# A change to a kernel

A Trainium2 kernel in raw Bass. Each change is traced through the code before it is run; then its result is given, and at the end why.

## The inputs

From the reference program:

~~~python
kernel_name = 'mk_vit_tower_d1_tok_img768_r4_baa32f'
~~~

The reference program's inputs, by name, type and shape:

~~~text
x: float32 [128, 3, 64, 64]
L0_tok_W: float32 [192, 768]
L0_tok_b: float32 [192]
L0_attn_W_attn: float32 [192, 576]
L0_attn_b_attn: float32 [576]
L0_attn_W_proj: float32 [192, 192]
L0_attn_b_proj: float32 [192]
L0_ffn_norm_scale: float32 [192]
L0_ffn_gate_w: float32 [16, 192]
L0_ffn_gate_b: float32 [16]
L0_ffn_mlp1_w: float32 [16, 768, 192]
L0_ffn_mlp1_b: float32 [16, 768]
L0_ffn_mlp2_w: float32 [16, 192, 384]
L0_ffn_mlp2_b: float32 [16, 192]
~~~

## The kernel

This version passes the check below. Parts that the changes do not touch are left out, as marked.

~~~python
import math
from contextlib import ExitStack
import numpy as np
import concourse.bass as bass
from concourse import mybir
ALU = mybir.AluOpType
ACT = mybir.ActivationFunctionType
AX_X = mybir.AxisListType.X
F32 = mybir.dt.float32
BF16 = mybir.dt.bfloat16
I32 = mybir.dt.int32
U32 = mybir.dt.uint32
P = 128
TOKENS = 2048
TILES = TOKENS // P
SEQ = 16
IMGS = P // SEQ
DIM = 192
HALF = DIM // 2
PATCH = 768
PCH = PATCH // P
HEADS, HD = 12, 16
HH = HEADS // 2
EXPERTS, TOPK = 16, 4
# ... lines 25 to 27 left out
LIMIT, ALPHA = 7.0, 1.702
NEG = -1e30
REGION = TOKENS + P
SPARE = EXPERTS * REGION
# ... lines 32 to 39 stand in the diff
V_N = DIM + HD
STAGES = 7
R_STAGES = 3
R_PAIRS = (SLOTS + 1) // 2
REST, LIN = INNER, 2 * INNER
LOADS_E = 7
GLU_B, LIN_B = 3 * INNER, 3 * INNER + ICH
W1_N = 3 * INNER + 2 * ICH
SILU_LIMIT = ALPHA * LIMIT / (1.0 + math.exp(-ALPHA * LIMIT))
# ... lines 49 to 55 stand in the diff
C_N = _at
def shape_constants():
    c = np.zeros((P, C_N), np.float32)
    def put(name, value):
        a, b = C_COLS[name]
        c[:, a:b] = value
    p = np.arange(P)
    inv = (1.0 / np.float32(10000.0) ** (np.arange(0, HD, 2, dtype=np.float32) / np.float32(HD))).astype(np.float32)
    angle = ((p % SEQ).astype(np.float32)[:, None] * inv[None, :]).astype(np.float32)
    put("ident", np.eye(P))
    put("cos", np.repeat(np.cos(angle), 2, axis=1))
    put("sin", np.repeat(np.sin(angle), 2, axis=1) * np.tile([-1.0, 1.0], HD // 2))
    put("head", (p[:, None] // HD) == np.arange(HH)[None, :])
    put("odd", (p[:, None] // SEQ % 2) == np.arange(2)[None, :])
# ... lines 70 to 79 stand in the diff
    put("owed", 16 * ((p[:, None] - 1) // 2))
    return c
def build(nc, x, consts, w_tok, b_tok, w_qkv, b_qkv, w_proj, nscale, w_gate, b_gate,
          w1, b1, w2, b2, out):
    routed = nc.dram_tensor("routed_rows", (SPARE + P, ROW), F32, kind="Internal").ap()
    with ExitStack() as ctx:
        def sb(name, shape, dt=F32):
            return ctx.enter_context(nc.sbuf_tensor(name, shape, dt))
        def bank(name):
            return ctx.enter_context(nc.psum_tensor(name, [P, 512], F32))
        def sem(name):
            return ctx.enter_context(nc.semaphore(name))
        banks = [bank(f"bank{i}") for i in range(8)]
        cst = sb("cst", [P, C_N])
        def const(name, rows=P):
            a, b = C_COLS[name]
            return cst[0:rows, a:b]
        ident = const("ident")
# ... lines 98 to 104 left out
        b1_sb = sb("b1_sb", [2 * ICH * EXPERTS, P])
        btok_bc = sb("btok_bc", [P, DIM])
        nscale_bc = sb("nscale_bc", [P, DIM])
        power = sb("power", [P, 1])
# ... lines 109 to 115 stand in the diff
        x_sb = [sb(f"x_sb{i}", [P, PCH, P]) for i in range(2)]
        stats1, mv1, ve1, rstd1 = sb("stats1", [P, 6]), sb("mv1", [P, 2]), sb("ve1", [P, 1]), sb("rstd1", [P, 1])
        xn = sb("xn", [P, DIM])
        xnT = sb("xnT", [HALF + 1, 2, P])
# ... lines 120 to 137 left out
        packet = [sb(f"packet{i}", [P, ROW]) for i in range(2)]
        tT = sb("tT", [HALF + 1, 2, P])
        top_v, top_i, top_f = sb("top_v", [P, 8]), sb("top_i", [P, 8], U32), sb("top_f", [P, TOPK])
# ... lines 141 to 145 left out
        comb = sb("comb", [P, EXPERTS])
        combT = sb("combT", [EXPERTS, P])
        chosen = sb("chosen", [P, EXPERTS], BF16)
        chosen_before = sb("chosen_before", [P, EXPERTS], BF16)
# ... lines 150 to 162 stand in the diff
        NY = 4
        rows = [wtok_sb[:].rearrange("p c d -> p (c d)")[:, ROW * i:ROW * (i + 1)] for i in range(5)]
        rows += [wproj_sb[:].rearrange("p c d -> p (c d)")[:, ROW * i:ROW * (i + 1)] for i in range(2)]
        rows += [pT[:].rearrange("p h q -> p (h q)")[:, 0:ROW], p_pair[:].rearrange("p h i k -> p (h i k)")[:, 0:ROW]]
        rows += [a[:, 0:ROW] for a in (rope_c, rope_s, qk)]
        rows += [x_sb[i][:, 4:6, :].rearrange("p c t -> p (c t)")[:, 0:ROW] for i in range(2)]
        rows += [k_spread_all[:, i].rearrange("p i a -> p (i a)")[:, INNER:INNER + ROW] for i in range(2)]
# ... lines 170 to 175 stand in the diff
        y_out = [x_sb[b // 2][:, 2 * (b % 2):2 * (b % 2) + 2, :].rearrange("p c t -> p (c t)")[:, 0:DIM]
                 for b in range(NY)]
        ps_e, ps_cT = banks[0][:, 0:DIM], banks[0][0:EXPERTS, 256:256 + P]
        ps_qk = banks[1][:, 0:2 * DIM]
        def turned(b, a, rows=HALF):
            return banks[b][0:rows, a:a + 2 * P].rearrange("p (c t) -> p c t", c=2)
        ps_yT = banks[2][:, 0:YCH * P].rearrange("p (c t) -> p c t", c=YCH)
        ps_r, ps_cnt = banks[2][:, 384:384 + EXPERTS], banks[2][:, 416:416 + EXPERTS]
        ps_qT, ps_b = turned(3, 0), banks[3][:, 256:256 + DIM]
        ps_kT, ps_g = turned(4, 0), banks[4][:, 256:256 + EXPERTS]
# ... lines 186 to 192 stand in the diff
        ps_yo = [banks[6][:, 0:DIM], banks[7][:, 0:DIM]]
        consts_in, wtok_in, wqkv_in, wsmall_in = sem("consts_in"), sem("wtok_in"), sem("wqkv_in"), sem("wsmall_in")
# ... lines 195 to 201 stand in the diff
                 "p_spread_ready pv_done yT_ready proj_done h1_ready stats2_ready mv2_ready "
                 "ve2_ready rstd2_ready x2_ready base_ready ssq_ready msq_ready rms_ready t_row_ready t_turned packed "
                 "tT_ready gated top_v_ready top_i_ready top_f_ready top_d_ready top_e_ready einv_ready top_w_ready "
                 "onehot_ready onehot_w_ready comb_ready weights_ready token_ready chosen_ready ranked comb_turned "
                 "combT_ready b2_done base_full place_ready onehot_r_ready row_f_ready row_i_ready "
# ... lines 207 to 218 stand in the diff
            if not (isinstance(count, int) and count <= 0):
                eng.wait_ge(semaphore, count)
        def rows_out(t, buf):
            return (t - buf) * 8 * TOPK
        def alone(eng):
            eng.nop(nofuse=True)
# ... lines 225 to 228 left out
        def pipeline(eng, stages, tiles, step, unroll, looped=None):
            first = -(-stages // unroll) * unroll
            last = first + ((looped or tiles) - first) // unroll * unroll
# ... lines 232 to 236 left out
            with eng.Fori(first, last - unroll + 1, unroll) as n0:
                for u in range(unroll):
                    step(lambda k: n0 + (u - k), lambda k, back=0: n0 + (u - k + 1 - back), u)
            for n in range(last, tiles + stages - 1):
                written_out(n)
        def owed_to(j, buf):
            if isinstance(j, int):
                return 16 * (j // 2 + 1) if j >= 0 else 0
            return (j - buf % 2) * 8 + 16
        def slots_of(pair, n):
            if pair is None:
# ... lines 248 to 259 stand in the diff
            sp.dma_start(x_sb[0][:], x[0]).then_inc(x_in[0], 16)
            sp.dma_start(wtok_sb[:], w_tok).then_inc(wtok_in, 16)
            sp.dma_start(cst[:], consts).then_inc(consts_in, 16)
            sp.dma_start(btok_bc[:], b_tok.to_broadcast([P, DIM])).then_inc(wsmall_in, 16)
            sp.dma_start(wqkv_sb[0:HALF], w_qkv).then_inc(wqkv_in, 16)
            sp.dma_start(wqkv_sb[HALF:HALF + 1, 1, :], b_qkv).then_inc(wqkv_in, 16)
            sp.dma_start(wproj_sb[:], w_proj).then_inc(wsmall_in, 16)
            sp.dma_start(nscale_bc[:], nscale.to_broadcast([P, DIM])).then_inc(wsmall_in, 16)
            sp.dma_start(wgate_sb[0:HALF], w_gate).then_inc(wsmall_in, 16)
            sp.dma_start(wgate_sb[HALF:HALF + 1, 1, :], b_gate).then_inc(wsmall_in, 16)
            sp.dma_start(b2_sb[:], b2).then_inc(wsmall_in, 16)
            sp.dma_start(b1_sb[:], b1[0].rearrange("e (c p) -> (e c) p", p=P)).then_inc(wsmall_in, 16)
            def load_x(t, buf):
                wait(sp, s["embedded"], t - 1)
                sp.dma_start(x_sb[buf][:], x[bass.ds(t, 1)].rearrange("a p c t -> (a p) c t")
                             ).then_inc(x_in[buf], 16)
            def load_expert(e):
                one = bass.ds(e, 1)
                half, third = P // 2, P - HALF
                for to, col, c, at, rows_n, a, n in (
# ... lines 280 to 282 left out
                    sp.dma_start(w1_sb[to:to + rows_n, one, col:col + n], w1[at:at + rows_n, c, one, a:a + n]
                                 ).then_inc(experts_in, 16)
                sp.dma_start(w2_sb[:, bass.ds(e, 1)], w2[:, bass.ds(e, 1)]).then_inc(experts_in, 16)
            def store_base(t):
                wait(sp, s["base_full"], t + 1)
                sp.dma_start(out[bass.ds(t * P, P), :], base[:, bass.ds(t, 1), :].rearrange("p a d -> p (a d)")
                             ).then_inc(base_out, 16)
# ... lines 290 to 293 left out
                load_expert(t - 1)
            with sp.Fori(8, TILES - 1, 2) as t0:
                for u in range(2):
                    load_x(t0 + u, u)
# ... lines 298 to 313 stand in the diff
            def load_rows(j, buf):
                wait(sp, added[buf % 2], owed_to(j - NX, buf))
                alone(sp)
                at = sp.value_load(table_i[0:1, 1, bass.ds(j, 1)], min_val=0, max_val=SPARE)
                sp.dma_start(rows[buf], routed[bass.ds(at, P), :]).then_inc(rows_in[buf], 16)
            for j in range(NX):
                load_rows(j, j)
            with sp.Fori(NX, SLOTS // NX * NX - NX + 1, NX) as j0:
                for u in range(NX):
                    load_rows(j0 + u, u)
            for j in range(SLOTS // NX * NX, SLOTS):
                load_rows(j, j % NX)
            for i in range(2):
                sp.wait_ge(added[i], 16 * ((SLOTS + 1 - i) // 2))
            sp.wait_ge(base_out, 16 * TILES)
        @block.tensor
        def _(pe):
            mm, turn = nc.tensor.matmul, nc.tensor.transpose
            def bank_free(*owed):
                for name, count in owed:
                    wait(pe, s[name], count)
            def embed(t, buf, loads):
                pe.wait_ge(x_in[buf], loads)
                for c in range(PCH):
                    last = mm(ps_e, x_sb[buf][:, c, :], wtok_sb[:, c, :], start=(c == 0), stop=(c == PCH - 1))
                last.then_inc(s["embedded"], 1)
            def turn_halves(t, dst, src, ready, done):
                pe.wait_ge(s[ready], t + 1)
                for c in range(2):
                    last = turn(dst[:, c, :], src[:, c * HALF:(c + 1) * HALF], ident)
                last.then_inc(s[done], 1)
            def rank(t):
                pe.wait_ge(s["chosen_ready"], t + 1)
                pe.wait_ge(s["chosen_before_ready"], t + 1)
                mm(ps_r, before_bf[:], chosen[:], start=True, stop=False)
                mm(ps_r, ones_bf[:], chosen_before[:], start=False, stop=True).then_inc(s["ranked"], 1)
            def turn_weights(t):
                pe.wait_ge(s["comb_ready"], t + 1)
                turn(ps_cT, comb[:], ident).then_inc(s["comb_turned"], 1)
            def qk_product(t):
                pe.wait_ge(s["xnT_ready"], t + 1)
                mm(ps_qk, xnT[0:HALF, 0, :], wqkv_sb[0:HALF, 0, 0:2 * DIM], start=True, stop=False)
                mm(ps_qk, xnT[:, 1, :], wqkv_sb[:, 1, 0:2 * DIM], start=False, stop=True).then_inc(s["qk_done"], 1)
            def v_product(t):
                mm(ps_v, xnT[0:HALF, 0, :], wqkv_sb[0:HALF, 0, 2 * DIM:], start=True, stop=False)
                mm(ps_v, xnT[:, 1, :], wqkv_sb[:, 1, 2 * DIM:], start=False, stop=True).then_inc(s["v_done"], 1)
            def scores(t):
# ... lines 361 to 363 left out
                for c in range(2):
                    for j in range(PAIRS):
                        a = j * GROUP
                        last = mm(ps_s[a:a + GROUP, c * n:(c + 1) * n], qT[:, c, a:a + GROUP],
                                  k_spread[:, c, j].rearrange("p h i k -> p (h i k)"), start=True, stop=True)
                last.then_inc(s["scores_done"], 1)
            def project(t):
                pe.wait_ge(s["yT_ready"], t + 1)
                for c in range(YCH):
                    last = mm(ps_p, yT[:, c, :], wproj_sb[:, c, :], start=(c == 0), stop=(c == YCH - 1))
                last.then_inc(s["proj_done"], 1)
            def gate(t):
                pe.wait_ge(s["tT_ready"], t + 1)
                mm(ps_g, tT[0:HALF, 0, :], wgate_sb[0:HALF, 0, :], start=True, stop=False)
                mm(ps_g, tT[:, 1, :], wgate_sb[:, 1, :], start=False, stop=True).then_inc(s["gated"], 1)
            def experts_bias(t):
                pe.wait_ge(s["combT_ready"], t + 1)
                mm(ps_b, combT[:], b2_sb[:], start=True, stop=True).then_inc(s["b2_done"], 1)
            def values(t, buf):
                pe.wait_ge(s["p_spread_ready"], t + 1)
                for h in range(HEADS):
                    g, c = h % (P // GROUP), h // (P // GROUP)
                    last = mm(ps_yT[g * GROUP:(g + 1) * GROUP, c, :], v_sb[:, buf, h * HD:(h + 2) * HD],
                              p_spread[:, h, :], start=True, stop=True)
                last.then_inc(s["pv_done"], 1)
            pe.wait_ge(wtok_in, 16)
            def step(tile, seen, n):
                par = n % 2
                if tile(0) is not None:
                    t = tile(0)
                    bank_free(("h0_ready", seen(0, 1)), ("combT_ready", seen(6, 1)))
                    embed(t, par, 16 * (t // 2 + 1) if isinstance(t, int) else (t - par) * 8 + 16)
                if isinstance(tile(0), int) and tile(0) == 0:
# ... lines 397 to 399 left out
                    pe.wait_ge(setup_pool, 3)
                    pe.wait_ge(setup_act, 2)
                    pe.wait_ge(setup_dve, 2)
# ... lines 403 to 405 left out
                if tile(2) is not None:
                    bank_free(("qT_ready", seen(2, 1)), ("base_full", seen(6, 1)))
# ... lines 408 to 413 left out
                if tile(6) is not None:
                    bank_free(("place_ready", seen(6, 1)), ("yT_ready", seen(3, 1)))
                    rank(tile(6))
                    if isinstance(tile(6), int) and tile(6) == TILES - 1:
                        mm(ps_cnt, ones_bf[:], chosen[:], start=True, stop=False)
                        mm(ps_cnt, ones_bf[:], chosen_before[:], start=False, stop=True).then_inc(counted, 1)
# ... lines 420 to 431 left out
                if tile(2) is not None:
                    bank_free(("sc1_ready", seen(2, 1)))
# ... lines 434 to 437 left out
                if tile(6) is not None:
                    bank_free(("base_full", seen(6, 1)), ("qT_ready", seen(2)))
                    experts_bias(tile(6))
                if tile(1) is not None:
# ... lines 442 to 458 stand in the diff
                wait(pe, r["rT_ready"], j - 1)
                for c in range(2):
                    a = c * (DIM - P)
                    last = turn(ps_rT[buf % 2][:, c, :], rows[buf][:, a:a + P], ident)
                last.then_inc(r["rows_turned"], 1)
            def first_layer(j, buf, whole_first):
# ... lines 465 to 470 left out
                def whole(start):
                    for part, dst in enumerate(parts):
                        for c in range(ICH):
                            a = part * LIN + c * P
                            last = mm(dst[:, c * P:(c + 1) * P], w[:, a:a + P], t[:, part, :],
                                      start=(start and c == 0), stop=(not start and c == ICH - 1))
                    return last
                def rest(start):
                    for c in range(ICH):
                        for part, dst in enumerate(parts):
                            k = half * (1 - part)
                            last = mm(dst[:, c * P:(c + 1) * P], w[k:k + half, REST + c * P:REST + (c + 1) * P],
                                      t[k:k + half, 1 - part, :],
                                      start=(start and c == 0), stop=(not start and c == ICH - 1))
                    return last
                order = (whole, rest) if whole_first else (rest, whole)
                order[0](True)
                last = order[1](False)
                last.then_inc(r["first_done"], 1)
            def second_layer(j, buf, expert):
                pe.wait_ge(r["act_ready"], j + 1)
                wait(pe, r["y_out_ready"], j - 1)
                for c in range(ICH):
                    last = mm(ps_yo[buf % 2], act_sb[buf % 4][:, c, :],
                              w2_sb[:, bass.ds(expert, 1), c, :].rearrange("p a f -> p (a f)"),
                              start=(c == 0), stop=(c == ICH - 1))
                last.then_inc(r["experts_done"], 1)
            def expert_of(j):
                return pe.value_load(table_i[0:1, 0, bass.ds(j, 1)], min_val=0, max_val=EXPERTS - 1)
            def r_step(pair, seen, n):
# ... lines 501 to 503 left out
                for j, buf in slots_of(pair(0), n):
                    turn_rows(j, buf, 16 * (j // NX + 1) if isinstance(j, int) else (j - buf) * (16 // NX) + 16)
                for (j, buf), expert in zip(slots_of(pair(2), n - 2), experts):
                    second_layer(j, buf, expert)
            pipeline(pe, R_STAGES, R_PAIRS, r_step, NX // 2, SLOTS // 2)
        @block.scalar
        def _(act):
            def copy(dst, src):
                return nc.scalar.activation(dst, src, ACT.Copy)
            for tile_T in (xnT, tT):
                act.wait_ge(setup_pool, 1)
                copy(tile_T[HALF:HALF + 1, 1, :], ones_bf[HALF:HALF + 1, :]).then_inc(setup_act, 1)
# ... lines 516 to 519 left out
            def spread_keys(t):
                act.wait_ge(s["k_turned"], t + 1)
                wait(act, s["scores_done"], t)
                for h in range(HH):
                    last = nc.scalar.activation(
                        k_spread[:, :, :, h], ps_kT.rearrange("p c (j i k) -> p c j i k", j=PAIRS, i=2),
                        ACT.Copy, scale=const("head", HALF)[:, h:h + 1])
                last.then_inc(s["k_spread_ready"], 1)
            def spread_probs(t):
                act.wait_ge(s["pT_ready"], t + 1)
                wait(act, s["pv_done"], t)
                for j in range(PAIRS):
                    a = j * GROUP
                    last = copy(p_spread[a:a + GROUP, :, a:a + GROUP], pT[a:a + GROUP])
                last.then_inc(s["p_spread_ready"], 1)
            def step(tile, seen, n):
# ... lines 536 to 569 left out
                    nc.scalar.activation(top_e[:], top_d[:], ACT.Exp, accum_out=esum[:]).then_inc(s["top_e_ready"], 1)
                if tile(1) is not None:
                    t = tile(1)
                    act.wait_ge(s["v_done"], t + 1)
# ... lines 574 to 580 stand in the diff
            act.wait_ge(experts_in, 16 * LOADS_E * EXPERTS)
            def gate(j, buf):
                b = buf % 2
                act.wait_ge(r["first_done"], j + 1)
                wait(act, r["act_ready"], j - 1)
                for c in range(ICH):
                    a = c * P
                    last = nc.scalar.activation(gate_act[b][:, a:a + P], ps_glu[b][:, a:a + P], ACT.Silu,
                                                bias=w1_now[b][:, GLU_B + c:GLU_B + c + 1], scale=ALPHA)
                last.then_inc(r["gate_ready"], 1)
            def copy_w1(j, buf, expert):
# ... lines 592 to 594 left out
                copy(w1_now[buf % 2][:], w1_sb[:, bass.ds(expert, 1), :].rearrange("p a f -> p (a f)")
# ... lines 596 to 599 left out
            def note_weight(j, buf, expert):
                wait(act, r["y_out_ready"], j - NX + 1)
                nc.scalar.activation(row_w[:, buf:buf + 1], rows[buf][:, bass.ds(expert + W_AT, 1)], ACT.Copy,
                                     scale=1.0 / ALPHA).then_inc(r["noted"], 1)
            def r_step(pair, seen, n):
                new, old = slots_of(pair(0), n), slots_of(pair(1), n - 1)
                experts = [act.value_load(table_i[0:1, 0, bass.ds(j, 1)], min_val=0, max_val=EXPERTS - 1)
# ... lines 607 to 619 left out
            pipeline(act, R_STAGES, R_PAIRS, r_step, NX // 2, SLOTS // 2)
        @block.vector
        def _(dve):
            V = nc.vector
            V.memset(chosen_before[:], 0.0).then_inc(s["chosen_before_ready"], 1)
            dve.wait_ge(consts_in, 16)
# ... lines 626 to 632 stand in the diff
            phk = [P, HEADS, SEQ]
            def h0_of(t):
                return h0[:, bass.ds(t, 1), :].rearrange("p a d -> p (a d)")
            def embed_add(t):
                dve.wait_ge(s["embedded"], t + 1)
                V.tensor_tensor(h0_of(t), ps_e, btok_bc[:], ALU.add).then_inc(s["h0_ready"], 1)
# ... lines 639 to 646 left out
            def norm(t):
                dve.wait_ge(s["rstd1_ready"], t + 1)
                wait(dve, s["xn_turned"], t)
                V.tensor_scalar(xn[:], h0_of(t), mv1[:, 0:1], rstd1[:], ALU.subtract, ALU.mult
                                ).then_inc(s["xn_ready"], 1)
            def rope_products(t):
                dve.wait_ge(s["qk_done"], t + 1)
                view = ps_qk.rearrange("p (h f u) -> p h f u", h=2 * HEADS, u=2)
                cos = const("cos").unsqueeze(1).to_broadcast([P, 2 * HEADS, HD])
                sin = const("sin").rearrange("p (f u) -> p f u", u=2).unsqueeze(1).to_broadcast(
                    [P, 2 * HEADS, HD // 2, 2])
                V.tensor_tensor(rope_c[:].rearrange("p (h d) -> p h d", d=HD),
                                ps_qk.rearrange("p (h d) -> p h d", d=HD), cos, ALU.mult
                                ).then_inc(s["rope_c_ready"], 1)
                V.tensor_tensor(rope_s[:].rearrange("p (h f u) -> p h f u", h=2 * HEADS, u=2),
                                view[:, :, :, ::-1], sin, ALU.mult).then_inc(s["rope_s_ready"], 1)
            def rope_add(t):
                dve.wait_ge(s["rope_s_ready"], t + 1)
                wait(dve, s["k_turned"], t)
                V.tensor_tensor(qk[:], rope_c[:], rope_s[:], ALU.add).then_inc(s["qk_ready"], 1)
            def score_first(t):
                dve.wait_ge(s["scores_done"], t + 1)
                of_pair = ps_s.rearrange("p (h i k) -> p h i k", h=HEADS, i=2)
                V.scalar_tensor_tensor(half_s[:], of_pair[:, :, 0], const("own")[:, 0:1],
                                       const("causal").unsqueeze(1).to_broadcast(phk), ALU.mult, ALU.add
                                       ).then_inc(s["half_s_ready"], 1)
            def score_second(t):
                of_pair = ps_s.rearrange("p (h i k) -> p h i k", h=HEADS, i=2)
                dve.wait_ge(s["half_s_ready"], t + 1)
                V.scalar_tensor_tensor(sc1[:], of_pair[:, :, 1], const("own")[:, 1:2], half_s[:], ALU.mult, ALU.add
                                       ).then_inc(s["sc1_ready"], 1)
            def score_max(t):
                dve.wait_ge(s["sc1_ready"], t + 1)
                V.tensor_reduce(rmax[:], sc1[:], AX_X, ALU.max).then_inc(s["rmax_ready"], 1)
            def score_minus_max(t):
                dve.wait_ge(s["rmax_ready"], t + 1)
                wait(dve, s["prob_ready"], t)
                V.tensor_tensor(sc2[:], sc1[:], rmax[:].unsqueeze(2).to_broadcast(phk), ALU.subtract
                                ).then_inc(s["sc2_ready"], 1)
            def prob_sum(t):
                dve.wait_ge(s["prob_ready"], t + 1)
                V.tensor_reduce(rsum[:], prob[:], AX_X, ALU.add).then_inc(s["rsum_ready"], 1)
# ... lines 689 to 691 left out
            def prob_inverse_own(t):
                dve.wait_ge(s["rinv_done"], t + 1)
                wait(dve, s["p_pair_ready"], 2 * t)
                V.tensor_tensor(rinv_own[:], rinv[:].unsqueeze(1).to_broadcast([P, 2, HEADS]),
                                const("odd").unsqueeze(2).to_broadcast([P, 2, HEADS]), ALU.mult
# ... lines 697 to 702 left out
            def attn_add(t):
                dve.wait_ge(s["proj_done"], t + 1)
                wait(dve, s["base_ready"], t)
                V.tensor_tensor(h1[:], ps_p, h0_of(t), ALU.add).then_inc(s["h1_ready"], 1)
# ... lines 707 to 714 left out
            def norm2(t):
                dve.wait_ge(s["rstd2_ready"], t + 1)
                wait(dve, s["ssq_ready"], t)
                V.tensor_scalar(x2[:], h1[:], mv2[:, 0:1], rstd2[:], ALU.subtract, ALU.mult
                                ).then_inc(s["x2_ready"], 1)
            def norm3(t, buf):
# ... lines 721 to 724 left out
                V.scalar_tensor_tensor(t_row[buf][:], x2[:], rms[:], nscale_bc[:], ALU.mult, ALU.mult
# ... lines 726 to 730 left out
            def top_index(t):
# ... lines 732 to 735 left out
                V.tensor_scalar(top_d[:], top_v[:, 0:TOPK], top_v[:, 0:1], None, ALU.subtract
# ... lines 737 to 740 left out
            def mark_experts(t):
                dve.wait_ge(s["top_f_ready"], t + 1)
                V.tensor_tensor(onehot[:], const("expert").unsqueeze(1).to_broadcast(pke),
                                top_f[:].unsqueeze(2).to_broadcast(pke), ALU.is_equal
                                ).then_inc(s["onehot_ready"], 1)
            def choose_experts(t):
# ... lines 747 to 750 left out
                with nc.allow_low_precision("counts of zero or one are exact"):
                    V.tensor_reduce(chosen[:], onehot[:].rearrange("p k e -> p e k"), AX_X, ALU.add
                                    ).then_inc(s["chosen_ready"], 1)
            def top_weights(t):
                dve.wait_ge(s["einv_ready"], t + 1)
                V.tensor_scalar(top_w[:], top_e[:], einv[:], None, ALU.mult).then_inc(s["top_w_ready"], 1)
            def weigh_experts(t):
                dve.wait_ge(s["top_w_ready"], t + 1)
                V.tensor_tensor(onehot_w[:], onehot[:], top_w[:].unsqueeze(2).to_broadcast(pke), ALU.mult
                                ).then_inc(s["onehot_w_ready"], 1)
            def combine(t):
                dve.wait_ge(s["onehot_w_ready"], t + 1)
                wait(dve, s["comb_turned"], t)
                V.tensor_reduce(comb[:], onehot_w[:].rearrange("p k e -> p e k"), AX_X, ALU.add
                                ).then_inc(s["comb_ready"], 1)
            def fill_packet(t, buf):
                dve.wait_ge(s["comb_ready"], t + 1)
                wait(dve, scattered[buf], rows_out(t, buf))
                V.tensor_copy(packet[buf][:, W_AT:W_AT + EXPERTS], comb[:]).then_inc(s["weights_ready"], 1)
                V.tensor_copy(packet[buf][:, ID_AT:ID_AT + 1].bitcast(I32), token_i[:, bass.ds(t, 1)]
# ... lines 771 to 776 stand in the diff
            def place_chosen(t):
                dve.wait_ge(s["place_ready"], t + 1)
                V.tensor_tensor(onehot_r[:], onehot[:], place[:].unsqueeze(1).to_broadcast(pke), ALU.mult
                                ).then_inc(s["onehot_r_ready"], 1)
            def place_sum(t):
                dve.wait_ge(s["onehot_r_ready"], t + 1)
                V.tensor_reduce(row_f[:], onehot_r[:], AX_X, ALU.add).then_inc(s["row_f_ready"], 1)
# ... lines 784 to 787 left out
            def add_bias(t):
                dve.wait_ge(s["b2_done"], t + 1)
                dve.wait_ge(s["base_ready"], t + 1)
                bt = base[:, bass.ds(t, 1), :].rearrange("p a d -> p (a d)")
                V.tensor_tensor(bt, bt, ps_b, ALU.add).then_inc(s["base_full"], 1)
            def step(tile, seen, n):
                def at(stage, work, *buf):
                    if tile(stage) is not None:
                        work(tile(stage), *buf)
                par5, par6 = (n - 5) % 2, (n - 6) % 2
                at(3, prob_sum)
                at(6, mark_experts)
                at(6, choose_experts)
                at(6, top_weights)
# ... lines 802 to 810 stand in the diff
                at(0, embed_stats)
                at(6, fill_packet, par6)
                at(4, attn_add)
# ... lines 814 to 825 left out
                at(2, score_first)
                at(2, score_second)
                at(5, top_index)
                at(5, top_float)
# ... lines 830 to 867 stand in the diff
                wait(dve, r["act_ready"], j - 1)
                V.tensor_tensor(lin[b].rearrange("p (c t) -> p c t", c=ICH),
                                ps_lin[b][:, 0:INNER].rearrange("p (c t) -> p c t", c=ICH),
                                w1_now[b][:, LIN_B:LIN_B + ICH].unsqueeze(2).to_broadcast([P, ICH, P]), ALU.add
# ... lines 872 to 875 left out
            def product(j, buf):
# ... lines 877 to 879 left out
                wait(dve, r["experts_done"], j - 3)
                V.scalar_tensor_tensor(act_sb[buf % 4].rearrange("p c t -> p (c t)"), gate_act[b], SILU_LIMIT, lin[b],
                                       ALU.min, ALU.mult).then_inc(r["act_ready"], 1)
            def weigh(j, buf):
# ... lines 884 to 889 stand in the diff
                for at in slots_of(pair(1), n - 1):
                    linear(*at)
                    product(*at)
                for at in slots_of(pair(2), n - 2):
                    weigh(*at)
            pipeline(dve, R_STAGES, R_PAIRS, r_step, NX // 2, SLOTS // 2)
        @block.gpsimd
# ... lines 897 to 903 stand in the diff
            G.memset(v_sb[:, :, DIM + 1:V_N], 0.0)
            G.memset(v_sb[:, :, DIM:DIM + 1], 1.0)
            G.memset(power[:], -0.5)
            G.memset(ones_f[:], 1.0).then_inc(setup_pool, 1)
            pool.wait_ge(setup_pool, 3)
            def inverse_root(t, var, scale, ready, tmp, tmp_ready, dst, free, dst_ready):
                pool.wait_ge(s[ready], t + 1)
                alone(pool)
                G.tensor_scalar(tmp[:], var, scale, EPS, ALU.mult, ALU.add).then_inc(s[tmp_ready], 1)
                pool.wait_ge(s[tmp_ready], t + 1)
                wait(pool, s[free], t)
                G.tensor_tensor(dst[:], tmp[:], power[:], ALU.pow).then_inc(s[dst_ready], 1)
            def scatter(t, buf):
# ... lines 917 to 921 left out
                for k in range(TOPK):
                    G.indirect_dma_start(out=routed, out_offset=bass.IndirectOffsetOnAxis(ap=row_i[buf][:, k:k + 1].bitcast(U32), axis=0),
                                         in_=packet[buf][:], in_offset=None).then_inc(scattered[buf], 16)
            def residual(t):
                pool.wait_ge(s["x2_ready"], t + 1)
                G.tensor_tensor(base[:, bass.ds(t, 1), :].rearrange("p a d -> p (a d)"), h1[:], x2[:], ALU.add
                                ).then_inc(s["base_ready"], 1)
            def normalise(t):
                pool.wait_ge(s["rinv_ready"], t + 1)
                wait(pool, s["pT_ready"], t)
                for i in range(2):
                    G.tensor_tensor(p_pair[:, :, i], prob[:], rinv_own[:, i].unsqueeze(2).to_broadcast(
                        [P, HEADS, SEQ]), ALU.mult).then_inc(s["p_pair_ready"], 1)
            def step(tile, seen, n):
# ... lines 936 to 946 left out
                    inverse_root(tile(4), ssq[:], 1.0 / DIM, "ssq_ready", msq, "msq_ready", rms, "t_row_ready",
                                 "rms_ready")
                    residual(tile(4))
# ... lines 950 to 962 stand in the diff
                    if isinstance(j, int) and j < 3:
                        wait(pool, added[(b - 1) % 2], owed_to(j - 1, b - 1))
                        alone(pool)
                    else:
                        owed = pool.value_load(table_i[0:1, 2, bass.ds(j, 1)], min_val=16, max_val=16 * SLOTS)
# ... lines 968 to 974 stand in the diff
           L0_ffn_norm_scale, L0_ffn_gate_w, L0_ffn_gate_b, L0_ffn_mlp1_w, L0_ffn_mlp1_b, L0_ffn_mlp2_w,
           L0_ffn_mlp2_b):
    import concourse.bacc as bacc
    from concourse.bass_utils import run_bass_kernel_spmd
    def lay(a, *shape):
        return np.ascontiguousarray(a).reshape(shape)
    def halves(w):
        return np.ascontiguousarray(np.asarray(w).reshape(2, HALF, -1).transpose(1, 0, 2))
    x = np.asarray(x)
    side, w = 4, 16
    patches = x.reshape(TILES, IMGS, 3, side, w, side, w).transpose(0, 4, 6, 2, 1, 3, 5)
    patches = patches.reshape(TILES, PCH, P, P).transpose(0, 2, 1, 3)
    w_tok = np.asarray(L0_tok_W).T.reshape(PCH, P, DIM).transpose(1, 0, 2)
    w1 = np.asarray(L0_ffn_mlp1_w).reshape(EXPERTS, INNER, 2, 2, HALF).transpose(4, 3, 0, 2, 1)
    b1 = np.asarray(L0_ffn_mlp1_b).reshape(1, EXPERTS, INNER, 2).transpose(0, 1, 3, 2)
    w2 = np.asarray(L0_ffn_mlp2_w).reshape(EXPERTS, DIM, ICH, P).transpose(3, 0, 2, 1)
    w_proj = np.zeros((P // GROUP, GROUP, YCH, DIM), np.float32)
    w_proj[:, 0:HD] = np.asarray(L0_attn_W_proj).reshape(YCH, P // GROUP, HD, DIM).transpose(1, 2, 0, 3)
    w_proj[-1, HD, -1] = np.asarray(L0_attn_b_proj)
    w_proj = w_proj.reshape(P, YCH, DIM)
    arrays = {
        "patches": lay(patches, TILES, P, PCH, P),
# ... lines 997 to 1003 left out
        "w_gate": halves(np.asarray(L0_ffn_gate_w).T),
# ... lines 1005 to 1011 left out
    args = [nc.dram_tensor(n, a.shape, F32, kind="ExternalInput").ap() for n, a in arrays.items()]
    out = nc.dram_tensor("out_rows", (TOKENS + P, DIM), F32, kind="ExternalOutput").ap()
    build(nc, *args, out)
    result = run_bass_kernel_spmd(nc, [arrays], core_ids=[0])
    return result.results[0]["out_rows"][:TOKENS].reshape(TILES * IMGS, SEQ, DIM)
~~~

## The check

Each version is built for the chip and then run in the instruction-level simulator with its race detector on. The run must end, and the outputs must be finite and agree with the reference within bounds. A version can fail by a data race, a semaphore race, a deadlock, NaN or inf, wrong values, a read of memory that it has not written, or a refusal by the build. The simulator fills memory that was never written with NaN and refuses most reads of bytes that still belong to an earlier tile.

## Change 1, to the kernel above

~~~diff
--- before.py
+++ after.py
@@ -32,8 +32,7 @@
 SLOTS = TOKENS * TOPK // P + EXPERTS - 1
 ROW = 212
 W_AT, ID_AT = DIM, DIM + EXPERTS
-PAD_SPLIT = (0, 8, 14, 16)
-TABLE_STEPS = 16
+TABLE_STEPS = 22
 GROUP = 32
 PAIRS = P // GROUP
 YCH = HEADS // (P // GROUP)
@@ -49,7 +48,7 @@
 C_COLS = {}
 _at = 0
 for _name, _n in (("ident", P), ("cos", HD), ("sin", HD), ("head", HH), ("odd", 2), ("own", 2), ("causal", SEQ),
-                  ("expert", EXPERTS), ("region", EXPERTS), ("grow", EXPERTS), ("tile", 1), ("next", 1), ("pad", 1),
+                  ("expert", EXPERTS), ("region", EXPERTS), ("grow", EXPERTS), ("tile", 1), ("next", 1), ("past", 1), ("row", 1), ("pad", 1),
                   ("before", P), ("token", TILES), ("owed", 1)):
     C_COLS[_name] = (_at, _at + _n)
     _at += _n
@@ -70,10 +69,12 @@
     put("own", ((p[:, None] // SEQ % 2) == np.arange(2)[None, :]) * HD ** -0.5)
     put("causal", np.where(np.arange(SEQ)[None, :] > (p % SEQ)[:, None], NEG, 0.0))
     put("expert", np.arange(EXPERTS)[None, :])
-    put("region", np.arange(EXPERTS)[None, :] * REGION)
+    put("region", np.arange(EXPERTS)[None, :] * REGION + P)
     put("grow", REGION)
     put("tile", SLOTS - 1 - p[:, None])
     put("next", SLOTS - p[:, None])
+    put("past", -P * (SLOTS - 1 - p[:, None]))
+    put("row", P - p[:, None])
     put("pad", TOKENS + p[:, None])
     put("before", p[:, None] < p[None, :])
     put("token", p[:, None] + P * np.arange(TILES)[None, :])
@@ -109,7 +110,7 @@
         ones_bf = sb("ones_bf", [P, P], BF16)
         before_bf = sb("before_bf", [P, P], BF16)
         token_i = sb("token_i", [P, TILES], I32)
-        pad_row = sb("pad_row", [P, ROW])
+        zero_row = sb("zero_row", [P, ROW])
         h0 = sb("h0", [P, TILES, DIM])
         base = h0
         v_sb = sb("v_sb", [P, 2, 2 * DIM])
@@ -150,13 +151,14 @@
         place = sb("place", [P, EXPERTS])
         row_f = sb("row_f", [P, TOPK])
         row_i = [sb(f"row_i{i}", [P, TOPK], I32) for i in range(2)]
-        cnt = sb("cnt", [P, EXPERTS])
+        cnt = sb("cnt", [P, EXPERTS + 1])
         cnt_i, cnt_i2 = sb("cnt_i", [P, EXPERTS], I32), sb("cnt_i2", [P, EXPERTS], I32)
-        fill_i = sb("fill_i", [1, EXPERTS], I32)
         ntile, tend = sb("ntile", [P, EXPERTS]), sb("tend", [P, EXPERTS])
         passed, jump, jumped = sb("passed", [P, EXPERTS]), sb("jump", [P, EXPERTS]), sb("jumped", [P, EXPERTS])
-        of_tile = sb("of_tile", [P, 6])
+        of_tile = sb("of_tile", [P, 10])
         ends_at = sb("ends_at", [P, EXPERTS])
+        fewer, left, lefts = sb("fewer", [P, EXPERTS]), sb("left", [P, EXPERTS]), sb("lefts", [P, EXPERTS])
+        pad_to = sb("pad_to", [P, SLOTS], I32)
         table_i = sb("table_i", [1, 3, SLOTS], I32)
         ones_f = sb("ones_f", [P, EXPERTS])
         NX = 16
@@ -170,6 +172,7 @@
         rT = [sb(f"rT{i}", [P, 2, P]) for i in range(2)]
         w1_now = [sb(f"w1_now{i}", [P, W1_N]) for i in range(2)]
         row_w = sb("row_w", [P, NX])
+        row_to = sb("row_to", [P, 4], I32)
         gate_act = [k_spread_all[:, b].rearrange("p i a -> p (i a)")[:, 0:INNER] for b in range(2)]
         lin = [v_sb[:, b, 0:INNER] for b in range(2)]
         act_sb = [p_spread[:, ICH * b:ICH * (b + 1), :] for b in range(4)]
@@ -186,7 +189,7 @@
         ps_v, ps_p = banks[5][:, 0:DIM], banks[5][:, 256:256 + DIM]
         ps_xT, ps_tT = turned(6, 0), turned(6, 256)
         ps_s = banks[7][:, 0:HEADS * GROUP]
-        ps_tab = banks[3][0:1, 0:3 * SLOTS]
+        ps_tab, ps_valid = banks[7][0:1, 0:3 * SLOTS], banks[7][:, 256:256 + SLOTS]
         ps_b1 = banks[4][:, 0:2 * ICH * EXPERTS]
         ps_glu, ps_lin = [banks[0], banks[1]], [banks[2], banks[3]]
         ps_rT = [turned(4, 0, P), turned(5, 0, P)]
@@ -195,7 +198,7 @@
         x_in = [sem("x_in0"), sem("x_in1")]
         experts_in, base_out, dump_out = sem("experts_in"), sem("base_out"), sem("dump_out")
         b1_turned = sem("b1_turned")
-        setup_pool, setup_dve, setup_act, pad_done = sem("setup_pool"), sem("setup_dve"), sem("setup_act"), sem("pad_done")
+        setup_pool, setup_dve, setup_act = sem("setup_pool"), sem("setup_dve"), sem("setup_act")
         names = ("embedded h0_ready stats1_ready mv1_ready ve1_ready rstd1_ready xn_ready xn_turned xnT_ready "
                  "qk_done v_done rope_c_ready rope_s_ready qk_ready v_ready q_turned k_turned qT_ready k_spread_ready scores_done "
                  "half_s_ready sc1_ready rmax_ready sc2_ready prob_ready rsum_ready rinv_done rinv_ready p_pair_ready pT_ready "
@@ -207,12 +210,11 @@
                  "chosen_before_ready").split()
         s = {n: sem(n) for n in names}
         scattered = [sem("scattered0"), sem("scattered1")]
-        counted, table_step, fill_ready, table_turned, table_ready, spare_out = (
-            sem(n) for n in ("counted", "table_step", "fill_ready", "table_turned", "table_ready", "spare_out"))
-        pads_out = [sem(f"pads_out{i}") for i in range(3)]
+        counted, table_step, table_turned, pad_to_ready, table_ready, heads_out = (
+            sem(n) for n in ("counted", "table_step", "table_turned", "pad_to_ready", "table_ready", "heads_out"))
         rows_in = [sem(f"rows_in{i}") for i in range(NX)]
         r_names = ("rows_turned rT_ready w1_ready noted first_done gate_ready lin_ready clip_ready act_ready "
-                   "experts_done y_out_ready").split()
+                   "experts_done row_to_ready y_out_ready").split()
         r = {n: sem("r_" + n) for n in r_names}
         added = [sem("r_added0"), sem("r_added1")]
         def wait(eng, semaphore, count):
@@ -248,12 +250,6 @@
                 return []
             whole = not isinstance(pair, int) or 2 * pair + 1 < SLOTS
             return [(2 * pair + i, (2 * n + i) % NX) for i in range(2 if whole else 1)]
-        def pad_regions(eng, i):
-            eng.wait_ge(fill_ready, 1)
-            with eng.Fori(PAD_SPLIT[i], PAD_SPLIT[i + 1] - 1, 2) as e0:
-                for u in range(2):
-                    at = eng.value_load(fill_i[0:1, bass.ds(e0 + u, 1)], min_val=0, max_val=SPARE - P)
-                    eng.dma_start(routed[bass.ds(at, P), :], pad_row[:]).then_inc(pads_out[i], 16)
         block = ctx.enter_context(nc.Block())
         @block.sync
         def _(sp):
@@ -298,16 +294,13 @@
                     load_expert(t0 + (u - 1))
                     store_base(t0 + (u - 8))
             load_expert(TILES - 1)
-            sp.wait_ge(pad_done, 1)
-            sp.dma_start(routed[SPARE:SPARE + P, :], pad_row[:]).then_inc(spare_out, 16)
-            sp.dma_start(out[TOKENS:TOKENS + P, :], pad_row[:, 0:DIM]).then_inc(dump_out, 16)
-            with sp.Fori(TILES - 8, TILES - 1) as t:
+            sp.wait_ge(setup_pool, 3)
+            sp.dma_start(out[TOKENS:TOKENS + P, :], zero_row[:, 0:DIM]).then_inc(dump_out, 16)
+            for e in range(EXPERTS + 1):
+                sp.dma_start(routed[e * REGION:e * REGION + P, :], zero_row[:]).then_inc(heads_out, 16)
+            with sp.Fori(TILES - 8, TILES) as t:
                 store_base(t)
-            pad_regions(sp, 0)
-            store_base(TILES - 1)
-            sp.wait_ge(spare_out, 16)
-            for i in range(3):
-                sp.wait_ge(pads_out[i], 16 * (PAD_SPLIT[i + 1] - PAD_SPLIT[i]))
+            sp.wait_ge(heads_out, 16 * (EXPERTS + 1))
             for buf in range(2):
                 sp.wait_ge(scattered[buf], 16 * TOPK * TILES // 2)
             sp.wait_ge(table_ready, 1)
@@ -442,17 +435,19 @@
                     bank_free(("v_ready", seen(1, 1)), ("h1_ready", seen(4)))
                     v_product(tile(1))
             unrolled(STAGES, TILES, step)
-            pe.wait_ge(s["base_full"], TILES)
+            pe.wait_ge(s["sc1_ready"], TILES)
             pe.wait_ge(table_step, TABLE_STEPS)
             for i in range(3):
-                last = mm(ps_tab[:, i * SLOTS:(i + 1) * SLOTS], of_tile[0:SLOTS, i:i + 1], ident[0:SLOTS, 0:SLOTS],
-                          start=True, stop=True)
-            last.then_inc(table_turned, 1)
+                mm(ps_tab[:, i * SLOTS:(i + 1) * SLOTS], of_tile[0:SLOTS, i:i + 1], ident[0:SLOTS, 0:SLOTS],
+                   start=True, stop=True)
+            mm(ps_valid, of_tile[0:SLOTS, 3:4].to_broadcast([SLOTS, P]), ident[0:SLOTS, 0:SLOTS],
+               start=True, stop=True).then_inc(table_turned, 1)
             pe.wait_ge(s["top_i_ready"], TILES)
             turn(ps_b1, b1_sb[:], ident[0:2 * ICH * EXPERTS, 0:2 * ICH * EXPERTS]).then_inc(b1_turned, 1)
             pe.wait_ge(table_ready, 1)
             pe.wait_ge(experts_in, 16 * LOADS_E * EXPERTS)
             pe.wait_ge(s["base_full"], TILES)
+            pe.wait_ge(pad_to_ready, 1)
             pe.wait_ge(s["row_i_ready"], TILES)
             def turn_rows(j, buf, count):
                 pe.wait_ge(rows_in[buf], count)
@@ -574,7 +569,6 @@
                     wait(act, s["pv_done"], t - 1)
                     copy(v_sb[:, (n - 1) % 2, 0:DIM], ps_v).then_inc(s["v_ready"], 1)
             unrolled(STAGES, TILES, step)
-            pad_regions(act, 1)
             nc.scalar.activation(x2sq[:, 0:1], power[:], ACT.Silu)
             act.wait_ge(table_ready, 1)
             act.wait_ge(setup_dve, 4)
@@ -626,7 +620,6 @@
             V.tensor_copy(before_bf[:], const("before")).then_inc(setup_dve, 1)
             V.tensor_copy(token_i[:], const("token")).then_inc(setup_dve, 1)
             dve.wait_ge(setup_pool, 2)
-            V.tensor_copy(pad_row[:, ID_AT:ID_AT + 1].bitcast(I32), const("pad")).then_inc(pad_done, 1)
             dve.wait_ge(setup_pool, 3)
             dve.wait_ge(wsmall_in, 16 * 7)
             pke = [P, TOPK, EXPERTS]
@@ -771,6 +764,8 @@
                               ).then_inc(s["token_ready"], 1)
             def place_all(t):
                 dve.wait_ge(s["ranked"], t + 1)
+                if isinstance(t, int) and t == TILES - 1:
+                    dve.wait_ge(counted, 1)
                 V.tensor_tensor(place[:], ps_r, const("region"), ALU.add).then_inc(s["place_ready"], 1)
                 V.tensor_tensor(chosen_before[:], chosen_before[:], chosen[:], ALU.add
                                 ).then_inc(s["chosen_before_ready"], 1)
@@ -802,9 +797,6 @@
                 at(3, prob_inverse)
                 at(3, prob_inverse_own)
                 at(6, weigh_experts)
-                if isinstance(tile(6), int) and tile(6) == TILES - 1:
-                    dve.wait_ge(counted, 1)
-                    V.tensor_tensor(fill_i[:], ps_cnt[0:1, :], const("region", 1), ALU.add).then_inc(fill_ready, 1)
                 at(5, norm3, par5)
                 at(6, combine)
                 at(0, embed_add)
@@ -830,38 +822,51 @@
                 at(2, score_max)
                 at(2, score_minus_max)
                 at(1, rope_add)
-                at(6, add_bias)
+                if n < TILES + STAGES - 2:
+                    at(6, add_bias)
             unrolled(STAGES, TILES, step)
             made = [0]
-            def then_wait(instruction):
-                instruction.then_inc(table_step, 1)
+            def tab(needs, op, *args):
+                if needs:
+                    dve.wait_ge(table_step, needs)
+                op(*args).then_inc(table_step, 1)
                 made[0] += 1
-                dve.wait_ge(table_step, made[0])
-            then_wait(V.tensor_scalar(cnt_i[:], ps_cnt, float(P - 1), None, ALU.add))
-            then_wait(V.tensor_scalar(cnt_i2[:], cnt_i[:], P.bit_length() - 1, None, ALU.logical_shift_right))
-            then_wait(V.tensor_copy(ntile[:], cnt_i2[:]))
-            then_wait(V.tensor_tensor_scan(tend[:], ones_f[:], ntile[:], 0.0, ALU.mult, ALU.add))
-            then_wait(V.tensor_scalar(jump[:], ntile[:], -float(P), float(REGION), ALU.mult, ALU.add))
-            then_wait(V.tensor_scalar(passed[:], tend[:], const("tile"), None, ALU.is_le))
-            then_wait(V.tensor_tensor(jumped[:], passed[:], jump[:], ALU.mult))
-            then_wait(V.tensor_reduce(of_tile[:, 2:3], passed[:], AX_X, ALU.add))
-            then_wait(V.tensor_reduce(of_tile[:, 3:4], jumped[:], AX_X, ALU.add))
-            then_wait(V.tensor_scalar(of_tile[:, 0:1], of_tile[:, 2:3], float(EXPERTS - 1), None, ALU.min))
-            then_wait(V.scalar_tensor_tensor(of_tile[:, 4:5], const("tile"), float(P), of_tile[:, 3:4],
-                                             ALU.mult, ALU.add))
-            then_wait(V.tensor_scalar(of_tile[:, 1:2], of_tile[:, 4:5], float(SPARE), None, ALU.min))
-            then_wait(V.tensor_scalar(ends_at[:], tend[:], const("next"), None, ALU.is_equal))
-            then_wait(V.tensor_reduce(of_tile[:, 3:4], ends_at[:], AX_X, ALU.max))
-            then_wait(V.tensor_tensor(of_tile[:, 5:6], of_tile[:, 3:4], passed[:, EXPERTS - 1:EXPERTS], ALU.max))
-            then_wait(V.scalar_tensor_tensor(of_tile[:, 2:3], of_tile[:, 5:6], 16.0, const("owed"), ALU.mult, ALU.add))
+            column = [of_tile[:, i:i + 1] for i in range(10)]
+            dve.wait_ge(counted, 1)
+            tab(0, V.tensor_scalar, cnt_i[:], ps_cnt, float(P - 1), None, ALU.add)
+            tab(0, V.tensor_copy, cnt[:, 0:EXPERTS], ps_cnt)
+            tab(1, V.tensor_scalar, cnt_i2[:], cnt_i[:], P.bit_length() - 1, None, ALU.logical_shift_right)
+            tab(2, V.tensor_tensor, fewer[:], cnt[:, 1:EXPERTS + 1], cnt[:, 0:EXPERTS], ALU.subtract)
+            tab(3, V.tensor_copy, ntile[:], cnt_i2[:])
+            tab(5, V.tensor_tensor_scan, tend[:], ones_f[:], ntile[:], 0.0, ALU.mult, ALU.add)
+            tab(5, V.tensor_scalar, jump[:], ntile[:], -float(P), float(REGION), ALU.mult, ALU.add)
+            tab(5, V.scalar_tensor_tensor, left[:], ntile[:], float(P), fewer[:], ALU.mult, ALU.add)
+            tab(6, V.tensor_scalar, passed[:], tend[:], const("tile"), None, ALU.is_le)
+            tab(6, V.tensor_scalar, ends_at[:], tend[:], const("next"), None, ALU.is_equal)
+            tab(9, V.tensor_tensor, jumped[:], passed[:], jump[:], ALU.mult)
+            tab(9, V.tensor_tensor, lefts[:], passed[:], left[:], ALU.mult)
+            tab(9, V.tensor_reduce, column[4], passed[:], AX_X, ALU.add)
+            tab(11, V.tensor_reduce, column[5], jumped[:], AX_X, ALU.add)
+            tab(12, V.tensor_reduce, column[6], lefts[:], AX_X, ALU.add)
+            tab(10, V.tensor_reduce, column[7], ends_at[:], AX_X, ALU.max)
+            tab(13, V.tensor_scalar, column[0], column[4], float(EXPERTS - 1), None, ALU.min)
+            tab(14, V.scalar_tensor_tensor, column[8], const("tile"), float(P), column[5], ALU.mult, ALU.add)
+            tab(15, V.scalar_tensor_tensor, column[3], column[6], cnt[:, 0:1], const("past"), ALU.add, ALU.add)
+            tab(16, V.tensor_tensor, column[9], column[7], passed[:, EXPERTS - 1:EXPERTS], ALU.max)
+            tab(19, V.scalar_tensor_tensor, column[1], column[3], float(P), column[8], ALU.min, ALU.add)
+            tab(20, V.scalar_tensor_tensor, column[2], column[9], 16.0, const("owed"), ALU.mult, ALU.add)
             assert made[0] == TABLE_STEPS
+            add_bias(TILES - 1)
+            dve.wait_ge(table_turned, 1)
+            V.tensor_copy(table_i[:].rearrange("p a j -> p (a j)"), ps_tab).then_inc(table_ready, 1)
+            V.tensor_scalar(pad_to[:], ps_valid, const("row"), const("pad"), ALU.is_lt, ALU.mult
+                            ).then_inc(pad_to_ready, 1)
             dve.wait_ge(b1_turned, 1)
             b1_now = ps_b1.rearrange("p (e g c) -> p e g c", e=EXPERTS, g=2)
             V.tensor_scalar(w1_sb[:, :, GLU_B:GLU_B + ICH], b1_now[:, :, 0], ALPHA, None, ALU.mult).then_inc(setup_dve, 1)
             V.tensor_scalar(w1_sb[:, :, LIN_B:LIN_B + ICH], b1_now[:, :, 1], 1.0, None, ALU.add).then_inc(setup_dve, 1)
-            dve.wait_ge(table_turned, 1)
-            V.tensor_copy(table_i[:].rearrange("p a j -> p (a j)"), ps_tab).then_inc(table_ready, 1)
             dve.wait_ge(table_ready, 1)
+            dve.wait_ge(pad_to_ready, 1)
             def linear(j, buf):
                 b = buf % 2
                 dve.wait_ge(r["first_done"], j + 1)
@@ -884,6 +889,9 @@
                 dve.wait_ge(r["experts_done"], j + 1)
                 wait(dve, added[buf % 2], owed_to(j - NY, buf))
                 dve.wait_ge(r["noted"], j + 1)
+                V.scalar_tensor_tensor(row_to[:, buf % NY:buf % NY + 1], rows[buf][:, ID_AT:ID_AT + 1].bitcast(I32),
+                                       float(TOKENS - 1), pad_to[:, bass.ds(j, 1)], ALU.min, ALU.max
+                                       ).then_inc(r["row_to_ready"], 1)
                 V.tensor_scalar(y_out[buf % NY], ps_yo[buf % 2], row_w[:, buf:buf + 1], None, ALU.mult
                                 ).then_inc(r["y_out_ready"], 1)
             def r_step(pair, seen, n):
@@ -897,7 +905,8 @@
         def _(pool):
             G = nc.gpsimd
             G.memset(ones_bf[:], 1.0).then_inc(setup_pool, 1)
-            G.memset(pad_row[:], 0.0).then_inc(setup_pool, 1)
+            G.memset(zero_row[:], 0.0).then_inc(setup_pool, 1)
+            G.memset(cnt[:, EXPERTS:EXPERTS + 1], 0.0)
             for buf in packet:
                 G.memset(buf[:], 0.0)
             G.memset(p_spread[:], 0.0)
@@ -950,13 +959,13 @@
                 if tile(6) is not None and tile(2) is None:
                     scatter(tile(6), (n - 6) % 2)
             unrolled(STAGES, TILES, step)
-            pad_regions(pool, 2)
             pool.wait_ge(base_out, 16 * TILES)
             pool.wait_ge(dump_out, 16)
             pool.wait_ge(table_ready, 1)
             def r_step(tile, seen, n):
                 if tile(2) is not None:
                     j, b = tile(2), (n - 2) % NX
+                    pool.wait_ge(r["row_to_ready"], j + 1)
                     pool.wait_ge(r["y_out_ready"], j + 1)
                     wait(pool, added[b % 2], owed_to(j - 2, b))
                     alone(pool)
@@ -968,7 +977,7 @@
                         pool.wait_ge(added[(b - 1) % 2], owed)
                         alone(pool)
                     G.indirect_dma_start(out=out, out_offset=bass.IndirectOffsetOnAxis(
-                        ap=rows[b][:, ID_AT:ID_AT + 1].bitcast(U32), axis=0),
+                        ap=row_to[:, b % NY:b % NY + 1].bitcast(U32), axis=0),
                         in_=y_out[b % NY], in_offset=None, compute_op=ALU.add).then_inc(added[b % 2], 16)
             pipeline(pool, R_STAGES, SLOTS, r_step, NX)
 def kernel(x, L0_tok_W, L0_tok_b, L0_attn_W_attn, L0_attn_b_attn, L0_attn_W_proj, L0_attn_b_proj,
~~~

### Trace

1. Hunks in order.
 - Constants: `PAD_SPLIT` goes, `TABLE_STEPS = 22`, new columns `past` and `row`, `region` shifted by P.
 - Buffers: `pad_row` becomes `zero_row`, `cnt` is 17 wide, `of_tile` is 10 wide. `fewer`, `left`, `lefts`, `pad_to`, `row_to` are new and `fill_i` goes.
 - PSUM: `ps_tab` moves from bank 3 to bank 7, and `ps_valid` is new in bank 7 at 256.
 - Semaphores: `pad_done`, `fill_ready`, `spare_out`, `pads_out` go; `pad_to_ready`, `heads_out`, `row_to_ready` come.
 - `pad_regions` goes on SP, ACT and Pool. SP writes 17 zero heads.
 - PE: the wait before the table is `sc1_ready`, there is a fourth matmul, and `pad_to_ready` is awaited.
 - DVE: `counted` is awaited in `place_all`, the last `add_bias` is deferred, the table chain is rewritten, and the table copy moves ahead of the b1 operations. `weigh` makes `row_to`.
 - Pool: memset of `cnt[:, 16]`, a wait on `row_to_ready`, and `row_to` as scatter index.

2. Region layout. REGION = 2176. Expert e has a zero head at e*2176..+127, and ranks start at e*2176+128. Rank 2047 lands on (e+1)*2176-1, just before the next head. Head 16 is SPARE..SPARE+127, inside the tensor of SPARE+P rows. Heads and scatters therefore touch disjoint rows. All 17 heads share `heads_out`, and SP waits for the whole 16*17, so no partial count is used.

3. Table arithmetic. SLOTS = 64+15 = 79, and partition p stands for tile g = 78-p. For expert e with T tiles before it, the `lefts` sum is P*T + cnt[e]-cnt[0]. Adding cnt[0] and `past` gives cnt[e]-P*(g-T), the valid count v. Column 8 is e*REGION+P*(g-T), and column 1 adds min(v,P). A full tile starts at its own ranks. A partial tile starts P-v rows early, on earlier ranks or the zero head. With all 16 passed, v = -P*(g-total) and column 8 = SPARE+P*(g-total), so the sum is exactly SPARE, within `max_val=SPARE`. `cnt[:, 16]` must be 0; Pool's memset precedes the third `setup_pool` increment, for which DVE waits.

4. Do the relaxed waits in the chain cover their operands? Numbered 1 to 22: `fewer` (4) needs 2, `ntile` (5) needs 3, `tend` (6), `jump` (7) and `left` (8) need 5. `passed` (9) and `ends_at` (10) need 6. `jumped` (11), `lefts` (12) and column 4 (13) need 9. Column 5 (14) needs 11, column 6 (15) needs 12, column 7 (16) needs 10. Column 0 (17) needs 13, column 8 (18) needs 14, column 3 (19) needs 15, column 9 (20) needs 16, column 1 (21) needs 19 and column 2 (22) needs 20. Each needed index includes the other operands' indices. All increments come from DVE, whose queue the Trainium skill's PSUM page calls strict FIFO. The count is 22, as the assert asks.

5. Padding. Row p is invalid when v < P-p, that is `is_lt` against `row`, and then the target is TOKENS+p. Otherwise pad_to is 0 and `max` keeps the token id. Id 2047 survives the `min` with 2047. Targets within one scatter stay distinct. Two in-flight scatters could meet in dump rows only when one is the last tile of an expert or a spare tile, and column 2 raises the owed count for exactly those.

6. `row_to` reuse. Slot j writes column buf%4 after `wait(dve, added[buf % 2], owed_to(j - NY, buf))`, so scatter j-4 has finished reading it. Pool reads after `row_to_ready` j+1. `rows[buf]` is reloaded only after `added` for j-16, which follows DVE's read.

7. Bank 2 at tile 15. `place_all(15)` reads `ps_r` while PE could be writing `ps_cnt` in the same bank; the new wait on `counted` orders them. It also keeps the old `chosen_before` intact for the count. PE posts `counted` right after the rank, with no wait between, so no cycle forms.

8. Bank 7. The last `ps_s` reader is `score_second`, and PE waits for `sc1_ready` 16. The table sits in columns 0:237 and `ps_valid` in 256:335, inside 512. Later `ps_yo[1]` writes follow PE's waits on `table_ready` and `pad_to_ready`. The stationary broadcast has step 0, and nothing printed forbids it.

9. Deferred bias. The last step has n = 21 and `n < 21` skips it; `add_bias(15)` comes after the chain. SP's `store_base(15)` needs `base_full` 16, which DVE reaches after waiting only for `counted`, `b2_done` and `base_ready`. PE still waits for `base_full` before reusing bank 3. No deadlock appears.

10. Moved b1 block. What did its place do? `ps_b1 = banks[4][:, 0:2 * ICH * EXPERTS]` is written by PE and read by two DVE `V.tensor_scalar` operations. Formerly DVE ran them before the table copy, so `table_ready` came after both reads. Now the order is: copy with `table_ready`, `pad_to` with `pad_to_ready`, `dve.wait_ge(b1_turned, 1)`, then the two reads, which increment `setup_dve` to 3 and 4.

11. Who reuses bank 4 first? `ps_rT = [turned(4, 0, P), turned(5, 0, P)]`, so slot 0 writes bank 4, columns 0:256, on all 128 partitions. That overlaps `ps_b1` byte for byte. PE's waits after `b1_turned` are `table_ready`, `experts_in`, `base_full`, `pad_to_ready` and `row_i_ready`. All DVE increments among them precede the b1 reads.

12. Does `turn_rows(0, 0, 16)` add the missing order? It waits for `rows_in[0]`, and `rT_ready` with j-1 = -1 is no wait. `rows_in[0]` comes from SP, which has waited for `base_full`, heads, scatters and `table_ready`, then runs `load_rows(0, 0)` whose `added` wait is empty. None carries `setup_dve` 3 or 4. PE's printed wait on `setup_dve` is for 2. ACT waits for 4, but PE's first transpose depends on nothing from ACT after that. Lines 501 to 503 at the head of PE's `r_step` are left out; the verdict rests on the printed waits.

13. In time the row load, about 2 µs, would usually let DVE finish first. No semaphore states it, and a delayed DVE would read transposed rows as biases or collide in the bank. The PSUM page asks for a semaphore guard per bank and quadrant between engines.

14. Weighing. Table arithmetic, head rows, dump rows, bank 7 and the deferred bias all hold. The one unclosed pair is DVE's reads of `ps_b1` in bank 4 against PE's `turn_rows` write for slot 0, which lost its order when `table_ready` moved ahead of them. The pair is unordered on every schedule, even where timing hides it, so a data race report is the forecast.

Verdict before the run: it fails with a data race (chance of passing: 21 in 100).

### Result

The version failed with a data race.

~~~text
PsumBankConflict: PSUM bank conflict (core 0): PE WRITE(bank4) and the earlier DVE READ(bank4) both use PSUM bank 4, partitions 0-31, and nothing orders them: the earlier instruction is DVE instruction #637 and engine PE is only synchronized with DVE instructions through #635.
Prior Instruction I-9304 : DVE TensorScalarPtr out=[dt.float32@w1_sb_set+1155:[[18528, 128], [1158, 16], [1, 3]]] in=[dt.float32@bank4_set+3:[[512, 128], [6, 16], [1, 3]], 1] op0=AluOpType.add reverse0=False op1=AluOpType.bypass reverse1=False apply_transpose=False is_tensor_scalar_addr=False is_scalar_tensor_tensor=False is_tensor_tensor_scan=False negate_second_output=False  update:S[setup_dve]++1
Current Instruction I-2664 :  PE Matmult wait:S[rows_in0]>=16 out=[dt.float32@bank4_set:[[512, 128], [1, 128]]] in=[dt.float32@cst_set:[[384, 128], [1, 128]], dt.float32@wtok_sb_set:[[1152, 128], [1, 128]]] start_tensor_calc=True stop_tensor_calc=True is_transpose=True tile_size=(128, 128) tile_position=(0, 0) 
  Fil
~~~

## Trying a fix

Steps 10 to 12 found this fault. DVE #637, the `LIN_B` read of `ps_b1`, posts `setup_dve`; PE's write is slot 0's `turn_rows`, started by `rows_in0`. PE knows DVE only through #635. Before that write PE needs `setup_dve` 4; one wait keeps the early table copy.

~~~diff
--- before.py
+++ after.py
@@ -449,4 +449,5 @@
             pe.wait_ge(s["base_full"], TILES)
             pe.wait_ge(pad_to_ready, 1)
+            pe.wait_ge(setup_dve, 4)
             pe.wait_ge(s["row_i_ready"], TILES)
             def turn_rows(j, buf, count):
~~~

The printed `setup_dve` increments number four: two at setup and one on each bias operation. A wait for 4 therefore puts both reads of bank 4 before `turn_rows(0, 0, 16)`. DVE reaches them after `b1_turned`, which PE posts earlier, so no cycle forms. ACT already waits for the same count. What remains is a second fault hidden behind the first, likely in the new row targets, dump-row scatters or left-out lines; the trace's arithmetic for them makes a pass likely. Chance of passing: 85 in 100.

The patched version passed the check.

The run confirms the cause and its cure; the patched version was not run on a chip. The added wait orders the reported write and both bias reads. What it gives up is overlap that was unsafe: PE's first row transpose can no longer start before those reads end, and the early table copy stays. The forecast's hidden second fault did not appear; the change's other hunks were not tested alone.

## Why change 1 failed

The rule comes from the Trainium skill's PSUM page: two engines on one bank and quadrant need a semaphore between them. Before the change the table copy's increment stood behind both bias reads on DVE's in-order queue, so PE's wait on `table_ready` covered them. On a chip an overlap raises `PSUM_COLLISION` and returns wrong data; a late DVE would read transposed rows as biases.

The trace in hindsight. The forecast was right, and steps 10 to 12 decided it. Step 9's "waiting only for `counted`, `b2_done` and `base_ready`" is false: the chain also waits on `table_step`, up to 20, though DVE's own earlier instructions meet those waits. Step 12 left the head of PE's `r_step` open; the message settles that no wait there supplies the order.

To carry over. When a change moves an instruction whose semaphore another engine awaits, list the neighbours on its queue that now fall after the signal, and check that what they read or write is still ordered, directly or through a chain of waits, before that engine reuses it; in PSUM check this by bank and quadrant.
